# A change to a kernel

A Trainium2 kernel in raw Bass. Each change is traced through the code before it is run; then its result is given, and at the end why.

## The inputs

From the reference program:

~~~python
kernel_name = 'mk_conv_attn_hybrid_d2_conv_nhwc128_a3e8ec'
~~~

The reference program's inputs, by name, type and shape:

~~~text
x: float32 [8, 56, 56, 128]
L0_conv_w_in: float32 [128, 128]
L0_conv_b_in: float32 [128]
L0_conv_dw_w: float32 [128, 1, 3, 3]
L0_conv_dw_b: float32 [128]
L0_conv_bn_g: float32 [128]
L0_conv_bn_b: float32 [128]
L0_conv_bn_m: float32 [128]
L0_conv_bn_v: float32 [128]
L0_conv_w_off: float32 [128, 72]
L0_conv_b_off: float32 [72]
L0_conv_w_msk: float32 [128, 36]
L0_conv_b_msk: float32 [36]
L0_conv_w_out: float32 [128, 128]
L0_conv_b_out: float32 [128]
L0_conv_ln1_g: float32 [128]
L0_conv_ln1_b: float32 [128]
L0_conv_w_fc1: float32 [128, 512]
L0_conv_b_fc1: float32 [512]
L0_conv_w_fc2: float32 [512, 128]
L0_conv_b_fc2: float32 [128]
L0_conv_ln2_g: float32 [128]
L0_conv_ln2_b: float32 [128]
L0_conv_gamma1: float32 [128]
L0_conv_gamma2: float32 [128]
L1_attn_Wq: float32 [128, 128]
L1_attn_Wk: float32 [128, 128]
L1_attn_Wv: float32 [128, 128]
L1_ffn_router_w: float32 [128, 8]
L1_ffn_router_b: float32 [8]
L1_ffn_expert_w: float32 [8, 128, 128]
L1_ffn_expert_b: float32 [8, 128]
~~~

## The kernel

This version passes the check below. Parts that the changes do not touch are left out, as marked.

~~~python
from contextlib import ExitStack
import concourse.bass as bass
from concourse import mybir
F32 = mybir.dt.float32
I32 = mybir.dt.int32
U32 = mybir.dt.uint32
ALU = mybir.AluOpType
ACT = mybir.ActivationFunctionType
AX = mybir.AxisListType
C = 128
IMG = 56
PAD = IMG + 2
TOK = IMG * IMG
ROWS = 8
CH = ROWS * IMG
NJ = IMG // ROWS
TT = 112
NT = CH // TT
G = 4
CG = C // G
P9 = 9
GP = G * P9
CORNERS = 4
POS = IMG + 1
BLK = 7
SLOTS2 = 7
CONV_AFTER = 2
PARTS = ((0, 4), (4, BLK))
TABLES = 3
LEAD = 8
FIRST = 1
PRIMED = 16
RING = 4
HID = 4 * C
NH = HID // C
NE = 8
NEG = -1.0e30
PT_BANKS = (6, 3)
FC1_BANKS = (6, 3)
K_BANK = 6
ROUTE_BANK = 3
WTS_BANK = 2
EXPERT_BANKS = (4, 5, 6)
MAGIC = 1597463007.0
FETCHED = GP - 1
DY = 4
VALID = DY - 1
NB = (POS + 2 * VALID - 1) // (2 * VALID)
STRIPES = (POS + VALID - 1) // VALID
APART = 2.5
ROWS_KEPT = 2 + DY
class Steps:
    def __init__(self, eng, sem):
        self.eng, self.sem, self.n = eng, sem, 0
    def did(self, ins):
        ins.then_inc(self.sem, 1)
        self.n += 1
        return ins
    def wait(self):
        self.eng.wait_ge(self.sem, self.n)
    def restart(self):
        self.wait()
        self.eng.sem_clear(self.sem)
        self.n = 0
def per_parity(j):
    return (NJ + 1) // 2 if j % 2 == 0 else NJ // 2
def build(nc, x, w, consts, out):
    N = x.shape[0]
    NTOK = N * TOK
    TILES = NTOK // 128
    SLOTS = TILES // BLK
    PAIR_TILES = 2 * TOK // 128
    PAIRS = N // 2
    CHUNKS = N * NJ
    assert N % 2 == 0 and PAIRS >= 3 and TILES % RING == 0 and TILES == PAIRS * SLOTS2 * BLK
    table = nc.dram_tensor("column_table", (TABLES * POS * G * PAD, 2 * CG), F32).ap()
    idx_d = nc.dram_tensor("corner_index", (NTOK, GP), U32).ap()
    wts_d = nc.dram_tensor("corner_weight", (NTOK, GP * CORNERS), F32).ap()
    tok_d = nc.dram_tensor("tokens", (NTOK, C), F32).ap()
    row_d = nc.dram_tensor("dense_rows", (N * NJ, ROWS_KEPT, CH), F32).ap()
    ctx = ExitStack()
    def sb(name, shape, dt=F32):
        return ctx.enter_context(nc.sbuf_tensor(name, shape, dt))
    def sem(name):
        return ctx.enter_context(nc.semaphore(name))
    with ctx:
        bank = [ctx.enter_context(nc.psum_tensor(f"bank{i}", [128, 512], F32)) for i in range(8)]
# ... lines 88 to 110 left out
        grid = sb("grid", [TT, 2, NT, GP])
        gidx = sb("gidx", [TT, NT * GP])
        ioff = sb("ioff", [TT, N])
        causal = sb("causal", [TT, CH])
# ... lines 115 to 122 left out
        dcol = sb("dcol", [128, NB + 2])
        w_out4 = sb("w_out4", [128, C])
        stripes = sb("stripes", [2 * PAD, NB, DY * CG])
        drow = sb("drow", [TT, ROWS_KEPT, NT])
# ... lines 127 to 131 left out
        hat = (xflat[0:2 * PAD, 0], xflat[0:2 * PAD, 1])
        ring = sb("ring", [128, RING, GP * CORNERS, CG])
        x0 = ring[0:TT].rearrange("p r e c -> p (r e c)")[:, 0:NJ * NT * C]\
            .rearrange("p (j t c) -> p j t c", j=NJ, c=C)
        proj0 = ring[0:TT].rearrange("p r e c -> p (r e c)")[:, NJ * NT * C:2 * NJ * NT * C]\
            .rearrange("p (j t c) -> p j t c", j=NJ, c=C)
        idx_r = sb("idx_r", [128, RING, GP], U32)
        wts_r = sb("wts_r", [128, RING, GP * CORNERS])
        y = sb("y", [128, 2, C])
        yT = sb("yT", [128, 128])
# ... lines 142 to 151 left out
        kT = sb("kT", [C, NJ, CH])
        v = sb("v", [TT, NJ * NT, C])
        cmax = sb("cmax", [TT, NJ])
        nmax = sb("nmax", [TT, 1])
        rsum = sb("rsum", [TT, 2, NJ])
        rinv = sb("rinv", [TT, 2])
        pT = sb("pT", [TT, 2, NT, TT])
        t1 = sb("t1", [TT, NT, C])
        lg = sb("lg", [TT, NT, NE])
        cmp1, cmp2 = (pT[:, k].rearrange("p t k -> p (t k)")[:, 0:NT * NE * NE]
                      .rearrange("p (t a b) -> p t a b", t=NT, a=NE) for k in range(2))
        rank = sb("rank", [TT, NT * NE])
        gate = sb("gate", [TT, NT, NE])
        sred = sb("sred", [TT, 3, NT])
        gT = qT[0:NE]
        o = xn
        arena = sb("arena", [128, 14 * NT * GP + 3 * NT * G + 2 * NE * C])
        S = arena[0:TT, 0:NJ * CH].rearrange("p (c n) -> p c n", c=NJ)
        ng = NT * GP
        pos, above, low, frac, my = (
            arena[0:TT, 2 * ng * k:2 * ng * (k + 1)].rearrange("p (a e) -> p a e", a=2) for k in range(5))
        rnd = arena[0:TT, 10 * ng:12 * ng].bitcast(I32).rearrange("p (a e) -> p a e", a=2)
        spot = arena[0:TT, 12 * ng:13 * ng]
        msk = arena[0:TT, 13 * ng:14 * ng]
        mred = arena[0:TT, 14 * ng:14 * ng + 3 * NT * G].rearrange("p (a e) -> p a e", a=3)
        hid = arena[:, 0:NH * 512].rearrange("p (m n) -> p m n", m=NH)
        x1T = arena[:, NH * 512:NH * 512 + BLK * 128]
        gamma = z[:, 0:2, :]
        x1s = arena[:, NH * 512 + BLK * 128:NH * 512 + 2 * BLK * 128].rearrange("p (k c) -> p k c", k=BLK)
        picked = arena[0:TT, 14 * ng + 3 * NT * G:].rearrange("p (b e c) -> p b e c", b=2, c=C)
        wts_p = bank[WTS_BANK][:, 0:GP * CORNERS]
        zeros = v[0:PAD, 0:2, :].rearrange("p g d -> p (g d)")
        cst_in = sem("cst_in")
        border_out = sem("border_out")
        x_in = [sem(f"x_in{i}") for i in range(2)]
        table_out = [sem(f"table_out{i}") for i in range(2)]
        iw_out = [sem(f"iw_out{i}") for i in range(2)]
        iw_in = sem("iw_in")
        passed = sem("passed")
        table_zeroed = sem("table_zeroed")
        x0_in = [sem(f"x0_in{j}") for j in range(NJ)]
        ident_in = sem("ident_in")
        w_in_in = sem("w_in_in")
        b_in_in = sem("b_in_in")
        cols_in = sem("cols_in")
        w_om_in = sem("w_om_in")
        b_om_in = sem("b_om_in")
        gathered = [sem(f"gathered{i}") for i in range(RING)]
        xb_in = [sem(f"xb_in{i}") for i in range(2)]
        tok_out = [sem(f"tok_out{i}") for i in range(2)]
        tok_in = [sem(f"tok_in{i}") for i in range(2)]
        o_out = sem("o_out")
        d_rows_out = sem("d_rows_out")
        d_rows_in = sem("d_rows_in")
        d_stripes_in = sem("d_stripes_in")
        zeroed = sem("zeroed")
        pad_zeroed = sem("pad_zeroed")
        consts_made = sem("consts_made")
        f_turned = sem("f_turned")
        f_padded = sem("f_padded")
        f_flat = sem("f_flat")
        f_projected = sem("f_projected")
        f_proj_kept = sem("f_proj_kept")
        f_convolved = sem("f_convolved")
        f_hidden = sem("f_hidden")
        f_logits = sem("f_logits")
        f_logits_read = sem("f_logits_read")
        f_mask_shifted = sem("f_mask_shifted")
        f_mask_exp = sem("f_mask_exp")
        f_iw_made = sem("f_iw_made")
        ring_free = sem("ring_free")
        wts_kept = sem("wts_kept")
        weighted = sem("weighted")
        tile_ready = sem("tile_ready")
        tile_begun = sem("tile_begun")
        y_made = sem("y_made")
        y_turned = sem("y_turned")
        yT_kept = sem("yT_kept")
        z_made = sem("z_made")
        z_kept = sem("z_kept")
        x1_made = sem("x1_made")
        x1_turned = sem("x1_turned")
        x1T_kept = sem("x1T_kept")
        fc1_made = sem("fc1_made")
        hid_kept = sem("hid_kept")
        fc2_made = sem("fc2_made")
        m_kept = sem("m_kept")
# ... lines 239 to 274 left out
        SC, SH, TMP = 0, 1, 2
        BV, BG, BB, BM, DB, DW = range(6)
# ... lines 277 to 288 left out
        NCONST = [0]
        BORDERS = 4
        def zero_borders(eng, n, count):
            for y0, below in ((0, 0), (POS - 1, 1)):
                eng.dma_start(table_v[n, y0, :, 1:1 + IMG, below].rearrange("g x d -> x g d"),
                              zeros[0:IMG, 0:G * CG].rearrange("p (g d) -> p g d", g=G)).then_inc(count, 16)
            for x_ in (0, PAD - 1):
                eng.dma_start(table_v[n, :, :, x_].rearrange("y g b d -> y g (b d)"),
                              zeros[0:POS, :].rearrange("p (g d) -> p g d", g=G)).then_inc(count, 16)
        STORES = 16 * CORNERS
        def primed(eng, sems):
            for x_ in sems:
                eng.sem_inc(x_, FIRST)
        def units(i, j, q):
            return i * (2 * NJ * (NJ + 1)) + 2 * j * (j + 1) + q * (j + 1)
        def units_below(i, j, q):
            return i * (2 * NJ * (NJ - 1)) + 2 * j * (j - 1) + q * j
        def units_of(par, i, j, q):
            n = [(jj + 2 - par) // 2 for jj in range(NJ)]
            return i * (NT * sum(n)) + NT * sum(n[:j]) + q * n[j]
        def follows(k):
            return k % BLK not in (k0 for k0, _ in PARTS)
        def turned_in(i, j):
            if isinstance(i, int) and i == 0:
                return []
            return [0, 1] if j == 0 else [j + 1] if j + 1 < NJ else []
        def proj_bank(i, c):
            return (3, 6)[c % 2] if isinstance(i, int) and i == 0 else 3
        def keys(j, c, q):
            return (q + 1) * TT if c == j else CH
        def turned(p, f):
            i, j = 2 * p + f // NJ, f % NJ
            return i * NJ + (min(j + 1, NJ) if j else 0)
        def dense_chunk(p, f):
            return 2 * p + f // NJ, f % NJ, p * (2 * NJ) + f
        def dense_done(count):
            return min(count, CHUNKS) if isinstance(count, int) else count
        def fronts_done(fronts):
            p, f = fronts
            if isinstance(p, int) and 2 * NJ * p + f > CHUNKS:
                return PAIRS, 0
            return p, f
        def timeline(eng, first_image, tile, attention, experts_front, mlp, dense):
            def attended(p, a):
                return 2 * p + a // NJ, a % NJ
            def slots(p):
                fixed = isinstance(p, int)
                for n in range(SLOTS2):
# ... lines 337 to 340 left out
                    for h, (k0, k1) in enumerate(PARTS):
                        att = not (fixed and p == 0 and n == 0 and h == 0)
                        i, j = attended(p, 2 * n - 1 + h)
                        now, then = (
                            None if fixed and 2 * NJ * p + f >= CHUNKS else (p, f)
                            for f in (2 * n + 1 + h, 2 * n + 2 + h))
                        g = i * NJ + j
# ... lines 348 to 354 left out
                        if att:
                            attention(i, j, h, s, (p, fronts[h]), first, second, now)
                        else:
                            tile(*first)
                            tile(*second)
                            dense(now)
                        experts_front((i, j) if att else None, (p, fronts[h]) if live[h] else None, third,
                                      2 * s + h, g if att else 0, now)
                        if last:
                            tile(p, n, k1 - 1)
                        mlp(s, n, h, last, (p, fronts[h] + 1), g + 1 if att else 0, between, then)
            first_image()
            for f in range(1, LEAD):
# ... lines 368 to 379 left out
        def _(sp):
            sp.dma_start(x0[:, 0], x_ch[0, 0]).then_inc(x0_in[0], 16)
            sp.dma_start(ident[:, :], consts["ident"]).then_inc(ident_in, 16)
            sp.dma_start(w_in[:, :], w["w_in"]).then_inc(w_in_in, 16)
            sp.dma_start(x0[:, 1], x_ch[0, 1]).then_inc(x0_in[1], 16)
# ... lines 385 to 387 left out
            def load_x(i, c):
                sp.wait_ge(f_turned, FIRST + i * NJ + max(c - 1, 0))
                sp.sem_inc(passed, 1)
                sp.dma_start(xin[:, c % 2], x_ch[i, c]).then_inc(x_in[c % 2], 16)
            def fill_table(i, c):
                source = proj0[:, c] if isinstance(i, int) and i == 0 else proj[:, c % 2]
                sp.wait_ge(f_proj_kept, FIRST + i * NJ + c + 1)
                sp.sem_inc(passed, 1)
                for below in range(2):
                    for half in range(2):
                        y0 = ROWS * c + 1 - below + half * NT
                        sp.dma_start(table_v[i % TABLES, y0:y0 + NT, :, 1:1 + IMG, below]
                                     .rearrange("t g x d -> x (t g) d"),
                                     source[half * IMG:(half + 1) * IMG].rearrange("p t (g d) -> p (t g) d", g=G))\
                            .then_inc(table_out[c % 2], 16)
            def store_corners(i, j):
                sp.wait_ge(f_iw_made, FIRST + i * NJ + j + 1)
                sp.sem_inc(passed, 1)
                sp.dma_start(idx_ch[i, j], idx_s.rearrange("p (t e) -> p t e", t=NT))\
                    .then_inc(iw_out[j % 2], 16)
                sp.dma_start(wts_ch[i, j], wts_s.rearrange("p (t e) -> p t e", t=NT))\
                    .then_inc(iw_out[j % 2], 16)
            def store_rows(i, j):
                with nc.allow_non_contiguous_dma("one value of a token"):
                    sp.dma_start(row_d[i * NJ + j].rearrange("q (t p) -> p q t", p=TT), drow[:, :, :])\
                        .then_inc(d_rows_out, 16)
            def load_stripes(i):
                for par in range(2):
                    sp.wait_ge(table_out[par], (i + 1) * (STORES * per_parity(par)))
                    sp.sem_inc(passed, 1)
                sp.wait_ge(d_kept, FIRST + i * NJ)
                sp.sem_inc(passed, 1)
                for b in range(2):
                    n = (STRIPES - b + 1) // 2
# ... lines 422 to 426 left out
            def load_rows(i, j, gd, fronts):
                p, f = fronts_done(fronts)
                sp.wait_ge(d_kept, FIRST + gd)
                sp.sem_inc(passed, 1)
                sp.wait_ge(f_logits, FIRST + p * (2 * NJ) + f)
                sp.sem_inc(passed, 1)
                sp.wait_ge(f_projected, FIRST + turned(p, f))
                sp.sem_inc(passed, 1)
                sp.wait_ge(d_rows_out, gd * 16 + 16)
                sp.sem_inc(passed, 1)
                sp.dma_start(xflat[0:2 * PAD].rearrange("p a n -> p (a n)"),
                             row_d[gd, 0:2].rearrange("a n -> (a n)").partition_broadcast(2 * PAD)).then_inc(d_rows_in, 16)
# ... lines 439 to 441 left out
            def dense(now):
                load_rows(*dense_chunk(*now), (0, LEAD))
            def first_image():
                for c in range(NJ):
                    if c == NJ - 2:
                        store_corners(0, 0)
                        sp.dma_start(b_out[:, :], w["b_out"].partition_broadcast(128)).then_inc(tok_out[0], 16)
                        sp.dma_start(b_fc2[:, :], w["b_fc2"].partition_broadcast(128)).then_inc(tok_out[1], 16)
                        sp.dma_start(lower[:, :], consts["lower"]).then_inc(o_out, 16)
                    fill_table(0, c)
                sp.wait_ge(iw_out[0], PRIMED + 32)
                for r in range(3):
                    ring_load(0, r)
# ... lines 455 to 459 left out
            def load_residual(s, half):
                k0, k1 = PARTS[half]
                sp.dma_start(x1[:, k0:k1, :], x_slot[s, :, k0:k1]).then_inc(xb_in[half], 16)
            def front(p, f):
# ... lines 464 to 472 left out
                if isinstance(i, int) and i == 0 and j == 1:
                    sp.wait_ge(iw_out[1], PRIMED + 32)
                    ring_load(0, 3)
                store_rows(i, j)
            def image_ready(i):
                for par in range(2):
                    sp.wait_ge(table_out[par], (i + 1) * (STORES * per_parity(par)))
                    sp.sem_inc(passed, 1)
                    sp.wait_ge(iw_out[par], PRIMED + (i + 1) * (32 * per_parity(par)))
                    sp.sem_inc(passed, 1)
            def ring_load(p, t):
                r = (p * PAIR_TILES + t) % RING
                sp.wait_ge(ring_free, p * PAIR_TILES + t + 1)
                sp.sem_inc(passed, 1)
                if not (isinstance(p, int) and p * PAIR_TILES + t == 0):
                    sp.wait_ge(iw_in, (p * PAIR_TILES + t) * 32)
                    sp.sem_inc(passed, 1)
                sp.dma_start(idx_r[:, bass.ds(r, 1)].rearrange("p o e -> p (o e)"), idx_t[p * PAIR_TILES + t])\
                    .then_inc(iw_in, 16)
                sp.dma_start(wts_r[:, bass.ds(r, 1)].rearrange("p o e -> p (o e)"), wts_t[p * PAIR_TILES + t])\
                    .then_inc(iw_in, 16)
            def tile(p, n, k):
                t = n * BLK + k + RING
                if isinstance(p, int) and p * PAIR_TILES + t >= TILES:
                    return
                if isinstance(p, int) and p * PAIR_TILES + t == RING:
                    image_ready(0)
                    sp.wait_ge(table_zeroed, 16 * BORDERS * (TABLES - 1))
                if t == PAIR_TILES // 2:
                    image_ready(2 * p + 1)
                if t == PAIR_TILES:
                    image_ready(2 * p + 2)
                ring_load(p, t)
            def attention(i, j, h, s, fronts, first, second, now):
                if first:
                    tile(*first)
                if second:
                    tile(*second)
            def mlp(s, n, half, last, fronts, n_att, between, then):
                k0, k1 = PARTS[half]
                if then:
                    i, j, gd = dense_chunk(*then)
                    if j == 0:
                        load_stripes(i)
                    load_rows(i, j, gd, fronts)
                if between:
                    tile(*between)
                sp.wait_ge(x2_made, FIRST + 2 * s + half + 1)
                sp.sem_inc(passed, 1)
                sp.dma_start(tok_slot[s, :, k0:k1], z[:, k0:k1, :]).then_inc(tok_out[half], 16)
                if not last:
                    load_residual(s + 1, half)
                sp.wait_ge(tok_out[half], PRIMED + s * 16 + 16)
                sp.sem_inc(passed, 1)
                if not (isinstance(s, int) and s == 0):
                    sp.wait_ge(t1_made, FIRST + s * (2 * NT) + NT * (half - 1))
                    sp.sem_inc(passed, 1)
                sp.dma_start(tin[:, half], tok_pair[s, half]).then_inc(tok_in[half], 16)
            def experts_front(unit, ahead, third, s, n_att, now):
                if ahead:
                    front(*ahead)
                if third:
                    tile(*third)
                if unit:
                    i, j = unit
                    sp.wait_ge(o_made, FIRST + i * NJ + j + 1)
                    sp.sem_inc(passed, 1)
                    sp.dma_start(out_ch[i, j], o[:, :, :]).then_inc(o_out, 16)
            timeline(sp, first_image, tile, attention, experts_front, mlp, dense)
            sp.wait_ge(o_out, PRIMED + 16 * N * NJ)
        @block.gpsimd
        def _(pool):
            def const(dst, src):
                pool.dma_start(dst, src).then_inc(cst_in, 16)
                NCONST[0] += 1
            pool.memset(zeros, 0.0).then_inc(zeroed, 1)
            pool.wait_ge(zeroed, 1)
            pool.dma_start(gidx[:, :], consts["gidx"]).then_inc(gathered[RING - 1], 16)
            zero_borders(pool, 0, border_out)
            with nc.allow_non_contiguous_dma("constants"):
                const(w_out[:, :], w["w_out"])
                const(w_fc1[:, :], w["w_fc1"])
                const(w_fc2[:, :, :], w["w_fc2"].rearrange("(m p) c -> p m c", p=C))
                const(b_fc1[:, :], w["b_fc1"].rearrange("(m p) -> p m", p=C))
                for k, (g_, a_, c_) in enumerate((("gamma1", "ln1_g", "ln1_b"), ("gamma2", "ln2_g", "ln2_b"))):
                    const(gamma[:, k, :], w[g_].partition_broadcast(128))
                    const(ln_a[:, k, :], w[a_].partition_broadcast(128))
                    const(ln_c[:, k, :], w[c_].partition_broadcast(128))
                const(wq[:, :], w["Wq"])
                const(wk[:, :], w["Wk"])
                const(wv[:, :], w["Wv"])
                const(w_rt[:, :], w["router_w"])
                const(w_ex[:, :, :], w["expert_w"].rearrange("e d c -> d e c"))
                const(b_ex[:, :], w["expert_b"])
                const(causal[:, :], consts["causal"])
                const(b_rt[:, :], w["router_b"].partition_broadcast(TT))
                const(dcol[:, :], consts["dense"])
                const(w_out4[:, :], w["w_out4"])
            for n in range(1, TABLES):
                zero_borders(pool, n, table_zeroed)
            pool.wait_ge(border_out, 16 * BORDERS)
            for par in range(2):
                pool.wait_ge(table_out[par], STORES * per_parity(par))
            def fill_ring(q, source):
                for r in range(RING):
                    pool.wait_ge(iw_in, q * (RING * 32) + (r + 1) * 32)
                    pool.sem_inc(tile_begun, 1)
                    for e in range(FETCHED):
                        pool.indirect_dma_start(
                            ring[:, r, e * CORNERS:(e + 1) * CORNERS, :].rearrange("p s c -> p (s c)"), None,
                            source, bass.IndirectOffsetOnAxis(ap=idx_r[:, r, e:e + 1], axis=0),
                        ).then_inc(gathered[r], 16)
                        if e == 5:
                            if r:
                                pool.wait_ge(gathered[r - 1], q * (16 * FETCHED) + 16 * FETCHED)
                            else:
                                pool.wait_ge(gathered[RING - 1], q * (16 * FETCHED) + PRIMED)
                            pool.sem_inc(tile_ready, 1)
            ends = [(n + 1) * TOK // 128 // RING for n in range(TABLES - 1)] + [TILES // RING]
            for n in range(TABLES):
                with pool.Fori(ends[n - 1] if n else 0, ends[n]) as q:
                    fill_ring(q, table[0:(n + 1) * POS * G * PAD])
            pool.wait_ge(gathered[RING - 1], 16 * FETCHED * (TILES // RING) + PRIMED)
            pool.sem_inc(tile_ready, 1)
        @block.scalar
        def _(act):
            primed(act, (f_padded, f_flat, f_hidden, f_mask_exp, yT_kept, x1T_kept, hid_kept, xnT_kept, qkv_kept, s_copied,
                         p_made, pT_kept[0], xmT_kept, route_exp, gT_kept, picked_made, wts_kept, d_distance, d_hat_made))
            with nc.allow_non_contiguous_dma("constants"):
                act.dma_start(cols[:, :], w["cols"]).then_inc(cols_in, 16)
                act.dma_start(w_om[:, :], w["w_om"]).then_inc(w_om_in, 16)
                act.dma_start(b_om[:, :], w["b_om"].partition_broadcast(TT)).then_inc(b_om_in, 16)
                act.dma_start(grid[:, :, :, :], consts["grid"].rearrange("p (a t e) -> p a t e", a=2, t=NT))\
                    .then_inc(iw_out[0], 16)
                act.dma_start(ioff[:, :], consts["ioff"]).then_inc(iw_out[1], 16)
            act.wait_ge(pad_zeroed, 1)
            def tile(p, n, k):
                if follows(k):
                    turned_tile(p * PAIR_TILES + n * BLK + k - 1)
                if isinstance(p, int) and p == 0 and n == 0 and k == 0:
                    keep_weights(p, n, k)
                keep_weights(p, n, k + 1)
            def keep_weights(p, n, k):
                t = p * PAIR_TILES + n * BLK + k
                if isinstance(p, int) and t >= TILES:
                    return
                act.wait_ge(iw_in, t * 32 + 32)
                act.wait_ge(weighted, FIRST + t)
                act.activation(wts_p, wts_r[:, bass.ds(t % RING, 1)].rearrange("p o e -> p (o e)"), ACT.Copy)\
                    .then_inc(wts_kept, 1)
            def turned_tile(t):
                act.wait_ge(y_turned, FIRST + t + 1)
                act.activation(yT[:, :], bank[7][:, 0:128], ACT.Copy).then_inc(yT_kept, 1)
            def mlp(s, n, half, last, fronts, n_att, between, then):
                k0, k1 = PARTS[half]
                cols_ = (k1 - k0) * 128
                turned_tile(s * BLK + k1 - 1)
                act.wait_ge(x1_turned, FIRST + s * 2 + half + 1)
                act.activation(x1T[:, 0:cols_], bank[half][:, 0:cols_], ACT.Copy).then_inc(x1T_kept, 1)
                act.wait_ge(fc2_made, FIRST + s * 2 + half)
                for c in range(NH):
                    act.wait_ge(fc1_made, FIRST + s * (2 * NH) + half * NH + c + 1)
                    act.activation(hid[:, c, 0:cols_], bank[FC1_BANKS[c % 2]][:, 0:cols_], ACT.Gelu,
# ... lines 636 to 639 left out
            def hats(gd, stage):
                ks = (2 * stage, 2 * stage + 1)
                for k in ks:
                    if stage:
                        act.wait_ge(d_summed, FIRST + gd * NB + k - 1)
                    else:
                        act.wait_ge(d_placed, FIRST + gd + 1)
                    act.activation(hat[k % 2], place, ACT.Abs, bias=dcol[0:2 * PAD, k:k + 1]).then_inc(d_distance, 1)
                act.wait_ge(d_distance, FIRST + gd * NB + 2 * stage + 2)
                act.activation(hats2, hats2, ACT.Relu, bias=dcol[0:2 * PAD, NB:NB + 1], scale=-1.0)\
                    .then_inc(d_hat_made, 1)
            def dense(now):
                for stage in range(NB // 2):
                    hats(dense_chunk(*now)[2], stage)
            def attention(i, j, h, s, fronts, first, second, now):
                g = i * NJ + j
                gd = dense_chunk(*now)[2] if now else 0
                act.wait_ge(xn_turned, FIRST + g + 1)
                act.activation(xnT[:, :], bank[0][:, 0:CH], ACT.Copy).then_inc(xnT_kept, 1)
# ... lines 659 to 668 left out
                def keep_scores(q, c):
                    u0 = units(i, j, q)
                    act.wait_ge(s_made, FIRST + u0 + c + 1)
                    act.wait_ge(p_turned, FIRST + (units(i, j, q - 1) + c + 1 if q else u0))
                    act.activation(S[:, c], bank[4 + c % 2][0:TT, 0:CH], ACT.Copy).then_inc(s_copied, 1)
                for c in range(j):
# ... lines 675 to 685 left out
                    def exponentials(c):
                        n = keys(j, c, q)
                        act.activation(S[:, c, 0:n], S[:, c, 0:n], ACT.Exp, bias=nmax[:, 0:1],
                                       accum_out=rsum[:, q % 2, c:c + 1]).then_inc(p_made, 1)
# ... lines 690 to 706 left out
            def keep_turned(i, c):
                act.wait_ge(f_turned, FIRST + i * NJ + c + 1)
                act.activation(xpad[:, 1 + ROWS * c:1 + ROWS * (c + 1), 1:1 + IMG],
                               bank[1][:, 0:CH].rearrange("c (h w) -> c h w", w=IMG), ACT.Copy)\
                    .then_inc(f_padded, 1)
                act.wait_ge(f_projected, FIRST + i * NJ + max(c - 1, 0))
                act.activation(xflat[:, c % 2].rearrange("c (t r w) -> c r t w", t=NT, w=IMG),
                               bank[1][:, 0:CH].rearrange("c (r t w) -> c r t w", t=NT, w=IMG), ACT.Copy)\
                    .then_inc(f_flat, 1)
            def first_image():
                for c in range(NJ):
                    keep_turned(0, c)
                    if c == CONV_AFTER:
                        hidden(0, 0)
                    if c == NJ - 2:
                        mask_exponentials(0, 0)
                act.wait_ge(consts_made, 3)
            def hidden(fi, fj):
                act.wait_ge(f_convolved, FIRST + fi * NJ + fj + 1)
                act.wait_ge(f_logits, FIRST + fi * NJ + max(fj - 1, 0))
                act.activation(hT[:, fj % 2], bank[1][:, 0:CH], ACT.Gelu,
                               bias=fold[:, SH:SH + 1], scale=fold[:, SC:SC + 1]).then_inc(f_hidden, 1)
            def mask_exponentials(fi, fj):
                act.wait_ge(f_mask_shifted, FIRST + fi * NJ + fj + 1)
                act.activation(msk, msk, ACT.Exp).then_inc(f_mask_exp, 1)
# ... lines 732 to 770 left out
        def _(dve):
# ... lines 772 to 775 left out
            def rsqrt(val, n, p, eps, scratch):
# ... lines 777 to 783 left out
                for _ in range(3):
# ... lines 785 to 787 left out
                    step.wait()
                    step.did(dve.scalar_tensor_tensor(y_, b_, 1.5, cur, ALU.add, ALU.mult))
                    step.wait()
                    cur = y_
                return y_
            def layer_norm(src, dst, n, p, eps):
                for k in range(n):
                    step.did(dve.bn_stats(st[0:p, k, :], src[:, k, :]))
                step.wait()
                for k in range(n):
                    step.did(dve.bn_aggr(mv[0:p, k, :], st[0:p, k, :]))
                step.wait()
                r = rsqrt(mv[0:p, 0:n, 1], n, p, eps, nwt)
                for k in range(n - 1):
                    step.did(dve.tensor_scalar(dst[:, k, :], src[:, k, :], mv[0:p, k, 0:1], r[:, k:k + 1],
                                               ALU.subtract, ALU.mult))
                return dve.tensor_scalar(dst[:, n - 1, :], src[:, n - 1, :], mv[0:p, n - 1, 0:1], r[:, n - 1:n],
                                         ALU.subtract, ALU.mult)
            for edge in (0, PAD - 1):
                dve.memset(xpad[:, edge, :], 0.0)
                dve.memset(xpad[:, 1:1 + IMG, edge:edge + 1], 0.0)
            dve.sem_inc(pad_zeroed, 1)
            dve.sem_inc(ring_free, RING)
            def fold_conv():
                dve.wait_ge(cols_in, 16)
                r = rsqrt(cols[:, BV:BV + 1], 1, C, 1e-5, nwt)
                step.did(dve.tensor_tensor(fold[:, SC:SC + 1], cols[:, BG:BG + 1], r, ALU.mult))
                step.did(dve.tensor_tensor(fold[:, TMP:TMP + 1], cols[:, DB:DB + 1], cols[:, BM:BM + 1],
                                           ALU.subtract))
                step.wait()
                step.did(dve.scalar_tensor_tensor(fold[:, SH:SH + 1], fold[:, TMP:TMP + 1], fold[:, SC:SC + 1],
                                                  cols[:, BB:BB + 1], ALU.mult, ALU.add))
                dve.wait_ge(ident_in, 16)
                for k in range(P9):
                    step.did(dve.tensor_scalar(diag[:, k, :], ident[:, :], cols[:, DW + k:DW + k + 1], None, ALU.mult))
                step.restart()
                dve.sem_inc(consts_made, 1)
            def shift_grid():
                dve.wait_ge(b_om_in, 16)
                for x_ in (iw_out[0], iw_out[1], gathered[RING - 1]):
                    dve.wait_ge(x_, PRIMED)
                for a in range(2):
                    step.did(dve.tensor_tensor(grid[:, a], grid[:, a],
                                               b_om[:, a * GP:(a + 1) * GP].unsqueeze(1).broadcast_to([TT, NT, GP]),
                                               ALU.add))
                step.restart()
                dve.sem_inc(consts_made, 1)
            def late_constants():
                dve.wait_ge(cst_in, 16 * NCONST[0])
                for x_ in (tok_out[0], tok_out[1], o_out):
                    dve.wait_ge(x_, PRIMED)
                step.did(dve.tensor_tensor(ln_a[:, :, :], ln_a[:, :, :], gamma[:, :, :], ALU.mult))
                step.did(dve.tensor_tensor(ln_c[:, :, :], ln_c[:, :, :], gamma[:, :, :], ALU.mult))
                step.restart()
                dve.sem_inc(consts_made, 1)
            def keep_z(s, k):
                t = s * BLK + k
                for half, (k0, k1) in enumerate(PARTS):
                    if k == k0:
                        dve.wait_ge(tok_out[half], PRIMED + s * 16)
                dve.wait_ge(z_made, FIRST + t + 1)
                dve.tensor_tensor(z[:, k, :], bank[7][:, 128:128 + C], b_out[:, :], ALU.add).then_inc(z_kept, 1)
            def multiply(p, n, k):
                t = p * PAIR_TILES + n * BLK + k
                r = t % RING
                dve.wait_ge(tile_ready, t + 2)
                dve.wait_ge(y_turned, FIRST + t - (1 if k % BLK else 0))
                dve.wait_ge(wts_kept, FIRST + t + 1)
                corners = ring[:, bass.ds(r, 1)].rearrange("p o e c -> p (o e) c")
                dve.tensor_tensor(
                    corners, corners, wts_p.unsqueeze(2).broadcast_to([128, GP * CORNERS, CG]), ALU.mult)\
                    .then_inc(weighted, 1)
            def sum_up(p, n, k):
                t = p * PAIR_TILES + n * BLK + k
                dve.wait_ge(weighted, FIRST + t + 1)
                dve.sem_inc(dve_passed, 1)
                step.restart()
                dve.tensor_reduce(
                    y[:, k % BLK % 2].rearrange("p (g c) -> p g c", g=G),
                    ring[:, bass.ds(t % RING, 1)].rearrange("p o (g e) c -> p (o g) c e", g=G), AX.X, ALU.add)\
                    .then_inc(y_made, 1)
                if follows(k):
                    keep_z(p * SLOTS2 + n, k - 1)
                dve.wait_ge(y_made, FIRST + t + 1)
                dve.sem_inc(ring_free, 1)
            def tile(p, n, k):
                multiply(p, n, k)
                sum_up(p, n, k)
            def mlp(s, n, half, last, fronts, n_att, between, then):
                k0, k1 = PARTS[half]
                nk = k1 - k0
                def shifted(k_):
                    return dve.tensor_tensor(x1s[:, k0:k1, :], x1[:, k0:k1, :],
                                             ln_c[:, k_].unsqueeze(1).broadcast_to([128, nk, C]), ALU.add)
                def normed_and_added(dst, k_):
# ... lines 883 to 892 left out
                    for k in range(k0, k1):
                        ins = dve.scalar_tensor_tensor(dst[:, k, :], z[:, k, :], r[:, k - k0:k - k0 + 1], x1s[:, k, :],
                                                       ALU.mult, ALU.add)
                        if k < k1 - 1:
                            step.did(ins)
                    return ins
                dve.wait_ge(xb_in[half], s * 16 + 16)
                step.did(shifted(0))
# ... lines 901 to 915 left out
            def set_places(gd):
                dve.wait_ge(d_rows_in, (gd + 1) * (16 * (1 + DY)))
                step.did(dve.tensor_scalar(column_row, column_row, dcol[0:2 * PAD, NB + 1:NB + 2], 1.0, ALU.subtract, ALU.min))
                step.wait()
                dve.scalar_tensor_tensor(place, column_row, -1.0, stripe_row, ALU.max, ALU.add).then_inc(d_placed, 1)
            def keep_part(p, f):
                gd = dense_chunk(p, f)[2]
                dve.wait_ge(d_summed, FIRST + gd * NB + NB)
                if not (isinstance(p, int) and p == 0 and f < 2):
                    dve.wait_ge(z_made, FIRST + p * PAIR_TILES + (f - 2) // 2 * BLK + (BLK if f % 2 else PARTS[0][1]))
                dve.tensor_tensor(part[:, f % 2], bank[0][:, 0:CH], row_wts, ALU.mult).then_inc(d_kept, 1)
            def dense(now):
                set_places(dense_chunk(*now)[2])
                keep_part(*now)
            def attention(i, j, h, s, fronts, first, second, now):
# ... lines 931 to 935 left out
                dve.wait_ge(xm_turned, FIRST + g)
                dve.wait_ge(o_out, PRIMED + g * 16)
                layer_norm(tin[:, buf], xn, NT, TT, 1e-5).then_inc(xn_made, 1)
                if now:
# ... lines 940 to 942 left out
                def chunk_max(q, c):
                    u0 = units(i, j, q)
                    if c < j:
                        dve.wait_ge(s_copied, FIRST + units_below(i, j, q) + c + 1)
                    else:
                        dve.wait_ge(s_made, FIRST + u0 + j + 1)
                        dve.wait_ge(p_turned, FIRST + u0)
# ... lines 950 to 955 left out
                def row_max(q):
                    step.wait()
                    dve.wait_ge(p_made, FIRST + units(i, j, q))
                    dve.tensor_reduce(nmax[:, 0:1], cmax[:, 0:j + 1], AX.X, ALU.max, negate=True)\
                        .then_inc(max_made, 1)
                    dve.wait_ge(max_made, FIRST + g * NT + q + 1)
# ... lines 962 to 991 left out
            def keep_projected(i, c):
                dve.wait_ge(f_projected, FIRST + i * NJ + c + 1)
                target = proj[:, c % 2]
                if isinstance(i, int) and i == 0:
                    target = proj0[:, c]
                else:
                    dve.wait_ge(table_out[c % 2], (i * per_parity(c) + c // 2) * STORES)
                dve.tensor_tensor(target, bank[proj_bank(i, c)][0:TT, :].rearrange("p (t c) -> p t c", t=NT),
                                  b_in[:, :].unsqueeze(1).broadcast_to([TT, NT, C]), ALU.add)\
                    .then_inc(f_proj_kept, 1)
            def first_image():
# ... lines 1003 to 1012 left out
                dve.wait_ge(table_out[1], STORES * per_parity(1))
                step.did(dve.memset(ring[:, :, FETCHED * CORNERS:, :], 0.0))
                step.restart()
            def front_positions(i, j):
# ... lines 1017 to 1044 left out
                step.wait()
                step.did(dve.scalar_tensor_tensor(spot, spot, 1.0, gidx[:, :], ALU.mult, ALU.add))
                step.wait()
                if j:
                    dve.wait_ge(iw_out[(j - 1) % 2], PRIMED + (i * per_parity(j - 1) + (j - 1) // 2 + 1) * 32)
                else:
                    dve.wait_ge(iw_out[0], PRIMED + i * (per_parity(0) * 32))
                step.did(dve.tensor_scalar(idx_s[:, :], spot, ioff[:, bass.ds(i, 1)], None, ALU.add))
            def front_weights(i, j):
# ... lines 1054 to 1073 left out
                step.restart()
                dve.sem_inc(f_iw_made, 1)
            def dense_rows(i, j):
                def of_last(a):
                    return a.rearrange("p (t e) -> p t e", t=NT)[:, :, FETCHED]
                third, over, stripe, inside = (dtmp[:, k] for k in range(4))
                if not (isinstance(i, int) and i * NJ + j == 0):
# ... lines 1081 to 1140 left out
            def add_experts(g):
                dve.wait_ge(experts_summed, FIRST + g * NT + NT)
                dve.tensor_tensor(o[:, :, :], bank[ROUTE_BANK][0:TT, :].rearrange("p (t c) -> p t c", t=NT),
                                  t1[:, :, :], ALU.add).then_inc(experts_read, 1)
                dve.wait_ge(experts_read, FIRST + g + 1)
                dve.sem_inc(o_made, 1)
            def experts_front(unit, ahead, third, s, n_att, now):
                if unit:
# ... lines 1149 to 1175 left out
        def _(pe):
# ... lines 1177 to 1179 left out
            def banks_left(fronts, n_mlp, n_att):
                p, f = fronts_done(fronts)
                pe.wait_ge(f_proj_kept, FIRST + turned(p, f))
                pe.wait_ge(f_logits_read, FIRST + p * (2 * NJ) + f)
                pe.wait_ge(m_kept, FIRST + n_mlp)
                pe.wait_ge(experts_read, FIRST + n_att)
            def tile(p, n, k):
                if follows(k):
                    project(p * SLOTS2 + n, k - 1)
            def sum_columns(i, gd, stage):
                if stage == 0:
                    pe.wait_ge(d_stripes_in, (i + 1) * 64)
                pe.wait_ge(d_hat_made, FIRST + gd * (NB // 2) + stage + 1)
                for k in (2 * stage, 2 * stage + 1):
                    rows = min(STRIPES - 2 * k, 2) * PAD
                    pe.matmul(bank[0][:, 0:CH], stripes[0:rows, k, :], hat[k % 2][0:rows],
                              start=(k == 0), stop=(k == NB - 1)).then_inc(d_summed, 1)
            def dense(now):
                i, _, gd = dense_chunk(*now)
                for stage in range(NB // 2):
                    sum_columns(i, gd, stage)
                pe.wait_ge(d_kept, FIRST + gd + 1)
            def project(s, k):
# ... lines 1203 to 1206 left out
                pe.wait_ge(yT_kept, FIRST + t + 1)
                pe.wait_ge(d_kept, FIRST + 2 * s + (1 if k < PARTS[0][1] - 1 else 2))
                pe.matmul(bank[7][:, 128:128 + C], yT[:, :], w_out[:, :], start=True, stop=False)
                p0 = k * 128
                if p0 // CH == (p0 + 127) // CH:
                    ins = pe.matmul(bank[7][:, 128:128 + C], part[:, p0 // CH, p0 % CH:p0 % CH + 128], w_out4[:, :],
                                    start=False, stop=True)
                else:
                    pe.matmul(bank[7][0:CH - p0, 128:128 + C], part[:, 0, p0:CH], w_out4[:, :], start=False, stop=True)
                    ins = pe.matmul(bank[7][CH - p0:128, 128:128 + C], part[:, 1, 0:128 - (CH - p0)], w_out4[:, :],
                                    start=False, stop=True)
                ins.then_inc(z_made, 1)
# ... lines 1219 to 1239 left out
            def attention(i, j, h, s, fronts, first, second, now):
# ... lines 1241 to 1255 left out
                def scores(q, c):
                    if q == 0 and c in (0, j):
                        pe.wait_ge(qkv_kept, FIRST + g * 3 + (3 if c == j else 1))
                    if c < 2:
                        pe.wait_ge(s_masked, FIRST + g * NT + q)
                    if j:
                        pe.wait_ge(s_copied, FIRST + units_below(i, j, q) + max(c - 1, 0))
                    pe.matmul(bank[4 + c % 2][0:TT, 0:keys(j, c, q)], qT[:, q * TT:(q + 1) * TT],
                              kT[:, c, 0:keys(j, c, q)],
                              start=True, stop=True).then_inc(s_made, 1)
                def turn(q, c):
                    pe.wait_ge(p_made, FIRST + units(i, j, q) + c + 1)
                    pe.wait_ge(pT_kept[c % 2], FIRST + units_of(c % 2, i, j, q) + c // 2)
                    for t in range(keys(j, c, q) // TT):
                        ins = pe.transpose(bank[PT_BANKS[c % 2]][0:TT, t * TT:(t + 1) * TT],
                                           S[:, c, t * TT:(t + 1) * TT], ident[0:TT, 0:TT])
                    ins.then_inc(p_turned, 1)
# ... lines 1273 to 1299 left out
            def turn_x(i, c):
                if isinstance(i, int) and i == 0:
                    source = x0[:, c]
                    pe.wait_ge(x0_in[c], 16)
                else:
                    source = xin[:, c % 2]
                    pe.wait_ge(x_in[c % 2], ((i - 1) * per_parity(c) + c // 2) * 16 + 16)
                pe.wait_ge(f_flat, FIRST + i * NJ + c)
                for t in range(NT):
                    ins = pe.transpose(bank[1][:, t * TT:(t + 1) * TT], source[:, t, :], ident[0:TT, 0:TT])
                ins.then_inc(f_turned, 1)
            def project_x(i, c):
                pe.wait_ge(f_flat, FIRST + i * NJ + c + 1)
                first = isinstance(i, int) and i == 0
                pe.wait_ge(f_proj_kept, FIRST + i * NJ + (max(c - 1, 0) if first else c))
                for t in range(NT):
                    ins = pe.matmul(bank[proj_bank(i, c)][0:TT, t * C:(t + 1) * C], xflat[:, c % 2, t * TT:(t + 1) * TT],
                                    w_in[:, :], start=True, stop=True)
                ins.then_inc(f_projected, 1)
# ... lines 1319 to 1335 left out
            def convolve(fi, fj):
                for k in range(P9):
                    dy, dx = k // 3, k % 3
                    ins = pe.matmul(bank[1][:, 0:CH], diag[:, k, :],
                                    xpad[:, ROWS * fj + dy:ROWS * fj + dy + ROWS, dx:dx + IMG],
                                    start=(k == 0), stop=(k == P9 - 1))
                ins.then_inc(f_convolved, 1)
            def find_logits(fi, fj):
                pe.wait_ge(f_hidden, FIRST + fi * NJ + fj + 1)
                for t in range(NT):
                    ins = pe.matmul(bank[0][0:TT, t * C:t * C + 3 * GP], hT[:, fj % 2, t * TT:(t + 1) * TT],
                                    w_om[:, :], start=True, stop=True)
                ins.then_inc(f_logits, 1)
# ... lines 1349 to 1393 left out
                def expert_half(m):
                    pe.matmul(bank[EXPERT_BANKS[m % 3]][0:TT, :], xnT[:, m // 2 * TT:(m // 2 + 1) * TT],
                              w_ex[:, 4 * (m % 2):4 * (m % 2) + 4, :], start=True, stop=True)\
                        .then_inc(experts_made, 1)
# ... lines 1398 to 1409 left out
                def sum_experts(t):
                    pe.wait_ge(picked_made, FIRST + g * (2 * NT) + 2 * t + 2)
                    total = bank[ROUTE_BANK][0:TT, t * C:(t + 1) * C]
                    pe.matmul(total, gT[:, t * TT:(t + 1) * TT], b_ex[:, :], start=True, stop=False)
                    for e in range(NE):
                        ins = pe.matmul(total, ident[0:TT, 0:TT], picked[:, t % 2, e], start=False, stop=(e == NE - 1))
                    ins.then_inc(experts_summed, 1)
# ... lines 1417 to 1425 left out
_CONV = ["w_in", "b_in", "dw_w", "dw_b", "bn_g", "bn_b", "bn_m", "bn_v", "w_off", "b_off", "w_msk", "b_msk",
         "w_out", "b_out", "ln1_g", "ln1_b", "w_fc1", "b_fc1", "w_fc2", "b_fc2", "ln2_g", "ln2_b", "gamma1", "gamma2"]
_NAMES = {"L0_conv_" + n: n for n in _CONV}
_NAMES.update({"L1_attn_" + n: n for n in ("Wq", "Wk", "Wv")})
_NAMES.update({"L1_ffn_" + n: n for n in ("router_w", "router_b", "expert_w", "expert_b")})
def shape_constants(n_images):
# ... lines 1432 to 1437 left out
    gidx = np.tile((e // P9 * PAD).astype(np.float32), (TT, NT))
    ioff = np.tile((np.arange(n_images) % TABLES * POS * G * PAD).astype(np.float32), (TT, 1))
# ... lines 1440 to 1444 left out
    lower = np.tile(np.tril(np.ones((NE, NE), np.float32), -1).reshape(1, -1), (TT, 1))
    return {"ident": np.eye(128, dtype=np.float32), "grid": grid.reshape(TT, -1), "gidx": gidx, "ioff": ioff,
            "causal": causal, "lower": lower, "dense": dense}
def kernel(**inputs):
# ... lines 1449 to 1459 left out
    arrays["w_out4"] = np.tile(arrays["w_out"][(G - 1) * CG:], (DY, 1))
    arrays["b_om"] = np.concatenate([taken["b_off"][0::2], taken["b_off"][1::2], taken["b_msk"]])
    consts = shape_constants(arrays["x"].shape[0])
    given = {**arrays, **{"const_" + k: a for k, a in consts.items()}}
    aps = {k: nc.dram_tensor("in_" + k, a.shape, mybir.dt.from_np(a.dtype), kind="ExternalInput").ap()
           for k, a in given.items()}
    out = nc.dram_tensor("out_0", arrays["x"].shape, F32, kind="ExternalOutput").ap()
# ... lines 1467 to 1470 left out
~~~

## The check

Each version is built for the chip and then run in the instruction-level simulator with its race detector on. The run must end, and the outputs must be finite and agree with the reference within bounds. A version can fail by a data race, a semaphore race, a deadlock, NaN or inf, wrong values, a read of memory that it has not written, or a refusal by the build. The simulator fills memory that was never written with NaN and refuses most reads of bytes that still belong to an earlier tile. The race detector takes semaphore waits and drains, with what follows from them, as order. Queue order serves between TensorE's matmuls and transposes, except in the row-tile case below; on another engine it does not order a compute instruction's write after an earlier compute instruction's read, whatever the distance. It also counts as data races, when nothing orders them, two engines on one PSUM bank and 32-partition quadrant, reads included; two matmuls from different row tiles of one tiling mode into one bank and quadrant; and two Pool instructions in which different Q7 cores both read or both write the same 16 partitions, the cores being counted from each operand's start partition. A wait on an engine's compute instruction covers its earlier compute instructions. Most reads of SBUF or PSUM bytes last written under another tensor's name are refused, padding included.

## Change 1, to the kernel above

~~~diff
--- before.py
+++ after.py
@@ -573,6 +573,8 @@
             pool.wait_ge(border_out, 16 * BORDERS)
             for par in range(2):
                 pool.wait_ge(table_out[par], STORES * per_parity(par))
+            def landed(r, count):
+                return 16 * count + (PRIMED if r == RING - 1 else 0)
             def fill_ring(q, source):
                 for r in range(RING):
                     pool.wait_ge(iw_in, q * (RING * 32) + (r + 1) * 32)
@@ -588,6 +590,8 @@
                             else:
                                 pool.wait_ge(gathered[RING - 1], q * (16 * FETCHED) + PRIMED)
                             pool.sem_inc(tile_ready, 1)
+                        if e % 2 and e > 1:
+                            pool.wait_ge(gathered[r], q * (16 * FETCHED) + landed(r, e - 1))
             ends = [(n + 1) * TOK // 128 // RING for n in range(TABLES - 1)] + [TILES // RING]
             for n in range(TABLES):
                 with pool.Fori(ends[n - 1] if n else 0, ends[n]) as q:
~~~

### Trace

1. The diff, hunk by hunk.
- Hunk 1 adds a Python helper `landed(r, count)` = 16·count, plus PRIMED (16) when r = 3. It emits no instruction.
- Hunk 2 adds, in Pool's `fill_ring`, after the gather of index e, for e = 3, 5, ..., 33, a wait `gathered[r] >= q*560 + landed(r, e-1)`. It touches the semaphores `gathered[0..3]` only. No buffer, bank, shape or index changes.

2. Constants. GP = 36, FETCHED = 35, so e runs 0..34 and each tile adds 16·35 = 560 to `gathered[r]`. The condition `e % 2 and e > 1` holds for 16 values of e, 3 to 33.

3. Who increments `gathered[r]`. Each gather ends in `.then_inc(gathered[r], 16)`. Slot 3 also gets `pool.dma_start(gidx[:, :], consts["gidx"]).then_inc(gathered[RING - 1], 16)`, the PRIMED 16. No printed line clears these semaphores. The existing waits are `gathered[r - 1] >= q*560 + 560` for r = 1..3, `gathered[3] >= q*560 + 16` for r = 0, DVE's `wait_ge(x_, PRIMED)` in `shift_grid`, and the final `16 * FETCHED * (TILES // RING) + PRIMED`. Each of Pool's is the total of every increment issued on that semaphore so far.

4. Can the new wait be reached? At index e, gathers 0..e of this tile have been issued, so the semaphore will end at base + 16(e+1), base being q·560 (+16 for r = 3).
- q = 0, r = 0, e = 3: wait 32, issued total 64.
- q = 0, r = 0, e = 5: wait 64, total 96.
- q = 0, r = 3, e = 3: wait 16 + 32 = 48, total 16 + 64 = 80.
- q = 10, r = 1, e = 17: wait 5600 + 256 = 5856, total 5888.
- last trip, r = 3, e = 33: wait base + 512, total base + 544.
The target is always 32 below the issued total. The gathers were issued earlier on Pool's own stream and a DMA, once issued, waits on nothing. The wait therefore always passes, which closes the deadlock question for the wait itself.

5. Can the delay form a cycle through `tile_ready`? At e = 5 the order is: wait on the previous slot, `pool.sem_inc(tile_ready, 1)`, then the new wait. The wait at e = 3 comes before that increment but depends only on Pool's own gathers. No other engine has to move first, so no cycle arises.

6. Is the base exact when a tile starts? Slot r of trip q−1 was waited to its full count at e = 5 of the next tile: r = 0 reaches q·560 by the wait in r = 1, and slot 3 reaches q·560 + 16 by the wait in r = 0 of trip q. For q = 0 that same wait covers the `gidx` load. The offsets in `landed` match these totals.

7. Which increments meet the new wait? Take the first one executed: q = 0, r = 0, e = 3, `gathered[0] >= 32`. Gathers 0, 1, 2, 3 are in flight with no wait between them, all on one semaphore. The arithmetic `landed(r, e - 1)` assumes gathers 0 and 1 finish first. The Trainium skill, "DMA: Bandwidth & Descriptors", states that for a software-generated DMA each of the 16 engines posts its own +1 independently, that nothing orders DMAs across the engines, and that with two DMAs in flight on one semaphore a later DMA's early completions can fill the count before the earlier one has landed. So 32 can be gathers 0 and 1 whole, or gathers 2 and 3's posts mixed in: eight engines that have finished all four gathers give 8·4 = 32 while the other eight have finished none. No line orders gather 2 or 3 after this wait; both are issued before it. The value 32 lies strictly between 0 and 64, the only totals fixed at that point, and different increments can meet it.

8. Does it repeat? At e = 5 six gathers are issued and the wait is 64 of 96, with the same gap of two DMAs. The same holds in every tile up to e = 33.

9. Does data depend on the partial count? DVE's `multiply` waits `tile_ready >= t + 2`. That value is raised at e = 5 of tile t+1, after the full-count wait on tile t's slot, or by the final increment. These lines are unchanged, so reads of `ring` stay ordered after all 35 gathers. The gathers write disjoint ranges `ring[:, r, e*4:(e+1)*4, :]`. Reuse of `idx_r` and `ring` runs through `ring_free` and `iw_in`, also unchanged.

10. Build. The wait value is q times a constant plus a Python integer, a register expression over the loop variable. The added load is 16·4 = 64 waits per loop body, with no memory growth and no new operand.

11. Weighing. Deadlock, data race and wrong values are closed by steps 4, 5 and 9. What remains is step 7: a wait on a partial count of a semaphore with four DMAs in flight, met on the first tile on every schedule. The forecast is a semaphore race at `gathered[0] >= 32`.

Verdict before the run: it fails with a semaphore race (chance of passing: 14 in 100).

### Result

The version failed with a semaphore race.

~~~text
SemaphoreRace: Pool (I-5271) waits for semaphore $124 gathered0 >= 32, which can be met by Pool (I-5255) (incremented it to 16), Pool (I-5258) (incremented it to 32) and also by Pool (I-5261) (incremented it to 48), Pool (I-5264) (incremented it to 64): on hardware the wait may pass after either.
~~~

## Trying a fix

Step 7 found this fault: `gathered0 >= 32` is the wait at e = 3 of the first tile, and the four Pool increments named are gathers 0 to 3. The repair must count every gather issued; `landed(r, e + 1)` does so at each odd e and keeps the throttle.

~~~diff
--- before.py
+++ after.py
@@ -592,5 +592,5 @@
                             pool.sem_inc(tile_ready, 1)
                         if e % 2 and e > 1:
-                            pool.wait_ge(gathered[r], q * (16 * FETCHED) + landed(r, e - 1))
+                            pool.wait_ge(gathered[r], q * (16 * FETCHED) + landed(r, e + 1))
             ends = [(n + 1) * TOK // 128 // RING for n in range(TABLES - 1)] + [TILES // RING]
             for n in range(TABLES):
~~~

At e = 3 the target becomes 64, the whole sum of four issued gathers; at e = 33 it is base + 544, again the whole sum. Later gathers are issued after the wait, so their increments are ordered behind it. Slot 3 still includes the 16 of `gidx`. Each target is reachable without another engine, so no deadlock arises. The pipeline now empties at each wait, but no data order is weakened. A pass is very likely. Chance of passing: 95 in 100.

The patched version passed the check.

The run confirms that `landed(r, e + 1)` cures the fault on every tile (the patched version was not run on a chip). It orders more than needed: the pair just issued must land too, so from gather 4 of a tile on, no pair overlaps the pair before it. Counting every gather issued is one repair, not the only one, so the "must" of the forecast is too strict: with the pairs of a slot alternating between two semaphores, each wait could leave the last pair in flight and still ask for the whole sum on its semaphore (not run).

## Why change 1 failed

By the checker's rule, an uncounted increment is safe when ordered after the wait or after the increments the wait counts. The increments of gathers 2 and 3 were ordered after neither. Before the change Pool's waits on `gathered` asked only for whole totals, such as `q * (16 * FETCHED) + 16 * FETCHED`.

By the code, only the checker objects (not run on a chip): an early pass affects only pacing; the gathers' destinations are disjoint, and `tile_ready` still follows a whole count.

The trace in hindsight. The forecast was right, and step 7 decided it. Step 10 rested on the builder accepting 64 more waits per loop body; the result settles that, since the version was built and run. The message names only one wait, so step 8's repeats stood on the code in that run. The patched version, with the same number of waits and larger targets, ran to the end with right values, which agrees with the closures in steps 4, 5 and 9.

To carry over. When a wait is added to limit the DMAs in flight, compare its value with the total of all increments issued on that semaphore at that point. A value below the total does not say which DMAs have landed, unless the increments it leaves out are ordered after those it counts.
